# A change to a kernel

A Trainium2 kernel in Tile. Each change is traced through the code before it is run; then its result is given, and at the end why.

## The inputs

From the reference program:

~~~python
kernel_name = 'mk_prb_d2_jaxref_r8_4517a7'
~~~

The reference program's inputs, by name, type and shape:

~~~text
L0_attn_h: float32 [16, 256, 128]
L0_attn_Wqvk: float32 [128, 384]
L0_attn_Wo: float32 [128, 128]
L0_ffn_router_w: float32 [8, 128]
L0_ffn_router_b: float32 [8]
L0_ffn_W: float32 [8, 128, 256]
L0_ffn_V: float32 [8, 128, 256]
L0_ffn_W_out: float32 [8, 256, 128]
L1_attn_Wq: float32 [8, 16, 16]
L1_attn_Wk: float32 [8, 16, 16]
L1_attn_Wv: float32 [8, 16, 16]
L1_attn_W1: float32 [128, 128]
L1_attn_W2: float32 [128, 128]
L1_attn_gn_w: float32 [128]
L1_attn_gn_b: float32 [128]
L1_ffn_Wr: float32 [128, 8]
L1_ffn_br: float32 [8]
L1_ffn_W1: float32 [8, 128, 512]
L1_ffn_b1: float32 [8, 512]
L1_ffn_W2: float32 [8, 512, 128]
L1_ffn_b2: float32 [8, 128]
~~~

## The kernel

This version passes the check below. Parts that the changes do not touch are left out, as marked.

~~~python
import math
from contextlib import ExitStack, nullcontext
import numpy as np
import concourse.bass as bass
import concourse.tile as tile
from concourse import mybir
from concourse.masks import make_identity
from concourse._compat import with_exitstack
F32 = mybir.dt.float32
BF16 = mybir.dt.bfloat16
I32 = mybir.dt.int32
AF = mybir.ActivationFunctionType
ALU = mybir.AluOpType
AX = mybir.AxisListType
PSUM = bass.MemoryType.PSUM
DRAM = bass.MemoryType.DRAM
P = 128
EPS = 1e-5
NEG = -1.0e30
H0 = 16
E = 8
CAP = 256
NSLOT = E * CAP
DH = 256
H1 = 8
FF = 512
NFC = FF // P
TOP_P = 0.8
# ... lines 29 to 54 left out
):
    nc = tc.nc
    B, S, D = h.shape
    N = B * S
    NT = N // P
    NBLK = NT // 4
# ... lines 61 to 63 left out
    const = ctx.enter_context(tc.tile_pool(name="const", bufs=1))
    xpool = ctx.enter_context(tc.tile_pool(name="xpool", bufs=1))
    w1pool = ctx.enter_context(tc.tile_pool(name="w1pool", bufs=1))
    dram = ctx.enter_context(tc.tile_pool(name="dram", bufs=1, space=DRAM))
    def bc(ap, shape):
        return ap.to_broadcast(list(shape))
    def tt(o, a, b, op, eng=None):
        (eng or nc.vector).tensor_tensor(o, a, b, op)
    x = xpool.tile([P, NT, D], F32)
    wqvk_sb = w1pool.tile([P, 3 * D], F32)
# ... lines 74 to 77 left out
    ident = const.tile([P, P], F32)
    make_identity(nc, ident)
    ident_bf = const.tile([P, P], BF16)
    nc.vector.tensor_copy(ident_bf, ident)
    ones = const.tile([P, P], F32)
    nc.vector.memset(ones, 1.0)
    before = const.tile([P, P], F32)
    nc.gpsimd.affine_select(
        out=before, in_=ones, compare_op=ALU.is_gt, fill=0.0, base=0, pattern=[[1, P]], channel_multiplier=-1
    )
    cmask = const.tile([P, 4, P], BF16)
    nc.vector.memset(cmask, 0.0)
    nc.gpsimd.affine_select(
        out=cmask, in_=cmask, compare_op=ALU.is_ge, fill=NEG, base=0, pattern=[[0, 4], [-1, P]], channel_multiplier=1
    )
    hm16 = const.tile([P, 2], F32)
    nc.vector.tensor_reduce(hm16, ident.rearrange("p (g j r) -> p j g r", g=4, j=2), AX.XY, ALU.add)
    blk16 = const.tile([P, H1], F32)
    nc.vector.tensor_reduce(blk16, ident.rearrange("p (h r) -> p h r", h=H1), AX.X, ALU.add)
    lower = const.tile([P, E, E], BF16)
    lower_eq = const.tile([P, E, E], BF16)
    for m, cmp in ((lower, ALU.is_gt), (lower_eq, ALU.is_ge)):
        nc.vector.memset(m, 1.0)
        nc.gpsimd.affine_select(
            out=m, in_=m, compare_op=cmp, fill=0.0, base=0, pattern=[[1, E], [-1, E]], channel_multiplier=0
        )
    ebase = const.tile([P, E], F32)
    nc.gpsimd.iota(ebase, pattern=[[CAP, E]], base=0, channel_multiplier=0, allow_small_or_imprecise_dtypes=True)
    carry = const.tile([P, E, NT], F32)
    nc.vector.memset(carry, 1.0)
    nc.vector.memset(carry[:, :, 0:1], 0.0)
    WR = D + 2
    xbufs = [dram.tile([NSLOT, WR], F32, name=f"xbuf{k}") for k in range(2)]
    ybuf = dram.tile([NSLOT + 1, D], F32)
    big = ctx.enter_context(tc.tile_pool(name="big", bufs=1))
    wk = ctx.enter_context(tc.tile_pool(name="wk", bufs=2))
    ps = ctx.enter_context(tc.tile_pool(name="ps", bufs=8, space=PSUM))
    def bank(shape, name="sc"):
        return ps.tile(shape, F32, tag="sc", name=name)
    chain = {"on": False, "last": None}
    def pe(ins):
        if chain["on"] and chain["last"] is not None:
            tc.add_manual_dep(
                ins.ins,
                chain["last"].name,
                mybir.DependencyInfo(mybir.DependencyClass.NoSync, mybir.DependencyReason.DATA),
                reason="order",
            )
        chain["last"] = ins.ins
        return ins
    def matmul(*args, **kw):
        return pe(nc.tensor.matmul(*args, **kw))
    def transpose(*args):
        return pe(nc.tensor.transpose(*args))
    xnw = big.tile([P, NT, WR], F32, tag="xnw")
    xnT = big.tile([P, N], F32)
    def ln_stats(mv, t, k):
        st = wk.tile([P, 6], F32, tag="lnst", bufs=4, name="st")
        nc.vector.bn_stats(st, x[:, t, :])
        nc.vector.bn_aggr(mv[:, k, :], st)
    def rsqrt_of(o, var):
        nc.vector.tensor_scalar(o, var, EPS, None, ALU.add)
        nc.scalar.activation(o, o, AF.Sqrt)
        nc.vector.reciprocal(o, o)
    def normalize(o, t, mv, rstd, k):
        nc.vector.tensor_scalar(o, x[:, t, :], mv[:, k, 0:1], rstd[:, k : k + 1], ALU.subtract, ALU.mult)
    mv0 = big.tile([P, NT, 2], F32)
    rstd0 = big.tile([P, NT], F32)
    def transpose0(i):
        pT = bank([P, 4, P], "pT")
        for k in range(4):
            t = 4 * i + k
            normalize(xnw[:, t, 0:D], t, mv0, rstd0, t)
            transpose(pT[:, k, :], xnw[:, t, 0:D], ident)
        nc.scalar.copy(xnT[:, 512 * i : 512 * i + 512], pT.rearrange("p k n -> p (k n)"))
    wqk = w1pool.tile([P, 2, 2, P], F32)
    nc.gpsimd.memset(wqk, 0.0)
    r32 = w1pool.tile([P, 32], F32)
    nc.vector.tensor_reduce(r32, ident.rearrange("p (j r) -> p r j", j=4), AX.X, ALU.add)
    km = w1pool.tile([P, 2], F32)
    nc.vector.tensor_reduce(km, r32[:, 0:16].rearrange("p (a r) -> p a r", a=2), AX.X, ALU.add)
    qm = w1pool.tile([P, 2], F32)
    nc.vector.tensor_scalar(qm, km, 1.0 / math.sqrt(D), None, ALU.mult)
    kone = r32[:, 16:17]
    spread = w1pool.tile([H0, H0, 8], F32)
    nc.vector.tensor_copy(spread, bc(ident[0:H0, 0:H0].unsqueeze(2), [H0, H0, 8]))
    for t in range(8):
        ln_stats(mv0, t, t)
# ... lines 166 to 174 left out
    wo_sb = w1pool.tile([P, D], F32)
# ... lines 176 to 180 left out
    rw_sb = w1pool.tile([E, D], F32)
    nc.sync.dma_start(rw_sb, router_w)
    rb_sb = w1pool.tile([P, E], F32)
    nc.sync.dma_start(rb_sb, router_b.partition_broadcast(P))
    zeros = wk.tile([P, 8 * WR], F32, tag="pt0", name="zeros")
    nc.gpsimd.memset(zeros, 0.0)
    for xbuf in xbufs:
        for q in range(2):
            half = xbuf[q * NSLOT // 2 : (q + 1) * NSLOT // 2, :]
            nc.sync.dma_start(half.rearrange("(p r) d -> p (r d)", p=P), zeros)
    nc.sync.dma_start(ybuf[NSLOT : NSLOT + 1, :], zeros[0:1, 0:D])
    WV_sb = big.tile([P, 2, E, DH], F32, tag="WV")
    nc.sync.dma_start(WV_sb[:, 0], W.rearrange("e d f -> d e f"))
    nc.sync.dma_start(WV_sb[:, 1], V.rearrange("e d f -> d e f"))
    Wout_sb = big.tile([P, E, DH // P, D], F32)
    nc.sync.dma_start(Wout_sb, W_out.rearrange("e (c p) d -> p e c d", p=P))
    wst = w1pool.tile([P, 3, 16], F32)
    for i, wsrc in enumerate((Wq, Wk, Wv)):
        nc.sync.dma_start(wst[:, i, :], wsrc.rearrange("h d e -> (h d) e"))
    rW1_sb = w1pool.tile([P, D], F32)
    nc.sync.dma_start(rW1_sb, rW1)
    rW2_sb = w1pool.tile([P, D], F32)
    nc.sync.dma_start(rW2_sb, rW2)
    gnw_sb = w1pool.tile([P, 1], F32)
    nc.sync.dma_start(gnw_sb, gn_w.unsqueeze(1))
    gnb_sb = w1pool.tile([P, 1], F32)
    nc.sync.dma_start(gnb_sb, gn_b.unsqueeze(1))
    wr_sb = w1pool.tile([P, E], F32)
    nc.sync.dma_start(wr_sb, Wr)
    br_sb = w1pool.tile([P, E], F32)
    nc.sync.dma_start(br_sb, br.partition_broadcast(P))
    b1_sb = w1pool.tile([E * NFC, P], F32)
    nc.sync.dma_start(b1_sb, fb1.rearrange("e (c p) -> (e c) p", p=P))
    b2_sb = w1pool.tile([E, D], F32)
    nc.sync.dma_start(b2_sb, fb2)
    def project(n):
        cols = slice(S * n, S * n + S)
        kU = wk.tile([P, 2, S], F32, tag="kU", name="kU")
        qM = wk.tile([P, 2, 2, S], F32, tag="qM", name="qM")
        pq = bank([P, 2, S], "pq")
        pk = bank([P, 2, S], "pk")
        for m, o in ((0, pq), (1, pk)):
            for s in range(2):
                matmul(o[:, s, :], lhsT=wqk[:, m, s, :], rhs=xnT[:, cols], start=True, stop=True)
        for a in range(2):
            nc.scalar.activation(qM[:, :, a, :], pq, AF.Copy, scale=qm[:, a : a + 1])
        nc.vector.tensor_scalar(kU, pk, kone, None, ALU.add)
        pv = bank([P, 2, P], "pv")
        for t in range(2):
# ... lines 230 to 236 left out
        va = wk.tile([P, 2, 8, 32], F32, tag="va", bufs=3, name="va")
        va4 = va.rearrange("p k h (d a) -> p (k h) d a", a=4)
        nc.gpsimd.memset(va4[:, :, :, 2:4], 1.0)
        nc.vector.tensor_copy(va4[:, :, :, 0:2], pv.rearrange("p k (h a d) -> p (k h) d a", a=2, d=8))
        return kU, qM, va
    def top(ops, u, js, nm):
        kU, qM, _ = ops
        banks = {j: bank([P, 512], "top") for j in js}
        todo = {j: [] for j in js}
        for j in js:
            r = slice(32 * j, 32 * j + 32)
            if u == 0:
                matmul(banks[j], lhsT=ident_bf, rhs=cmask.rearrange("p j k -> p (j k)"), start=True, stop=True)
# ... lines 250 to 253 left out
            else:
# ... lines 255 to 257 left out
                for a in range(2):
                    todo[j].append((out[:, a], qM[r, s, a, P:S], kU[r, s, :], False, S))
        def after():
            for j in js:
                if u == 0:
                    o = nm[:, 0].rearrange("p (h j) -> p h j", j=4)[:, :, j]
                    i = banks[j].rearrange("p (a k) -> p a k", k=P)
                else:
                    o = nm[:, 1].rearrange("p (h j) -> p h j", j=4)[:, 2 * u - 2 : 2 * u, j]
                    i = banks[j].rearrange("p (a k) -> p a k", a=2)
                nc.vector.tensor_reduce(o, i, AX.X, ALU.max, negate=True)
        return todo, after
    def top_rows(ops, nm):
        qM = ops[1]
        pm = bank([16, S], "pm")
        for c in range(2):
            transpose(pm[:, c * P : c * P + P], nm[:, c, :], ident)
        mT = wk.tile([16, S], F32, tag="mT", name="mT")
        nc.vector.tensor_copy(mT, pm)
        for s in range(2):
            for a in range(2):
                h0 = 8 * s + 4 * a
                nc.sync.dma_start(qM[16:P:32, s, a, :], mT[h0 : h0 + 4, :])
    def weights(ops, u, js, pts):
        kU, qM, _ = ops
        if u not in pts:
            pts[u] = wk.tile([P, 4, 512], F32, tag="pt1" if u == 0 else "pt0", bufs=1 if u == 0 else 2, name="pt")
# ... lines 285 to 287 left out
        for j in js:
# ... lines 289 to 293 left out
            else:
                s = u - 1
                todo[j].append((banks[j], kU[r, s, 0:P], qM[r, s].rearrange("p a k -> p (a k)"), True, 2 * S))
        def after():
            for j in js:
                nc.scalar.activation(pt[:, j, :], banks[j], AF.Exp)
            diag = pt[:, js[0] : js[0] + 2, :]
            if u == 0:
                diag, m = diag.rearrange("p j (a q) -> p (j a) q", q=P), 8
            else:
                diag, m = diag.rearrange("p j (a q) -> p (j a) q", q=S)[:, :, 0:P], 4
            return nc.gpsimd.affine_select(
                out=diag,
                in_=diag,
                compare_op=ALU.is_ge,
                fill=0.0,
                base=0,
                pattern=[[0, m], [1, P]],
                channel_multiplier=-1,
            )
        return todo, after
    def together(*parts):
        todo = {}
        for t, _ in parts:
            todo.update(t)
        sent = dict.fromkeys(todo, 0)
        while any(todo.values()):
            j = min((k for k in todo if todo[k]), key=lambda k: sent[k])
            out, lhsT, rhs, start, n = todo[j].pop(0)
            matmul(out, lhsT=lhsT, rhs=rhs, start=start, stop=True, skip_group_check=True)
            sent[j] += n
        return [after() for _, after in parts]
    def values(ops, s, pts, num, dd):
        va = ops[2]
        av = bank([P, 2, S], "av")
        for j in range(4):
            matmul(
# ... lines 331 to 333 left out
                start=True,
                stop=False,
            )
        for j in range(4):
            matmul(
                av[32 * j : 32 * j + 32, :, P:S],
                lhsT=va[:, 1, 4 * s + j, :],
                rhs=pts[0][:, j, 256 * s : 256 * s + 256].rearrange("p (a q) -> p a q", a=2),
                start=False,
                stop=True,
            )
        sv = wk.tile([P, 2, S], F32, tag="sv", name="sv")
        nc.scalar.copy(sv, av)
        nc.sync.dma_start(dd[8 * s : 8 * s + 8, :].rearrange("(a j) q -> j a q", a=2), sv[2:P:32, :, :])
        for a in range(2):
            r = slice(64 * s + 32 * a, 64 * s + 32 * a + 32)
            nc.sync.dma_start(num[r, :], sv[a:P:4, a, :])
    def denominators(dd):
        dc = wk.tile([P, 32], F32, tag="dc", name="dc")
        nc.sync.dma_start(dc, dd.rearrange("r (c q) -> (r c) q", q=32))
        dr = wk.tile([P, 32], F32, tag="dr", name="dr")
        nc.vector.reciprocal(dr, dc)
        di = dram.tile([H0, S], F32, tag="di", bufs=3, name="di")
        nc.sync.dma_start(di.rearrange("r (c q) -> (r c) q", q=32), dr)
        den = wk.tile([H0, S], F32, tag="den", name="den")
        nc.sync.dma_start(den, di)
        return den
    def divide(num, den):
        pd = bank([P, S], "pd")
        matmul(pd, lhsT=spread.rearrange("r g d -> r (g d)"), rhs=den, start=True, stop=True)
        wv = wk.tile([P, S], F32, tag="wv", name="wv")
        tt(wv, num, pd, ALU.mult)
        return wv
    def project_out(n, wv):
        po = bank([P, 2, P], "po")
        for c in range(2):
            matmul(po[:, c, :], lhsT=wv[:, c * P : c * P + P], rhs=wo_sb, start=True, stop=True)
        t = 2 * n
        tt(x[:, t : t + 2, :], po, x[:, t : t + 2, :], ALU.add)
    idx = big.tile([P, 2, NT], I32)
    def pairwise(v, tie, nt, tags):
        vj = bc(v.unsqueeze(2), [P, nt, E, E])
        vi = bc(v.unsqueeze(3), [P, nt, E, E])
        g = wk.tile([P, nt, E, E], BF16, tag=tags[0], name="pw_g")
        q = wk.tile([P, nt, E * E], BF16, tag=tags[1], name="pw_q")
        q4 = q.rearrange("p t (i j) -> p t i j", i=E)
        tt(g, vj, vi, ALU.is_gt)
        tt(q4, vj, vi, ALU.is_equal)
        tt(q, q, bc(tie.rearrange("p i j -> p (i j)").unsqueeze(1), [P, nt, E * E]), ALU.mult)
        tt(g, g, q4, ALU.add)
        return g
    def route():
        rwT = w1pool.tile([P, E], F32)
        prw = bank([P, 512], "prw")
        transpose(prw[:, 0:E], rw_sb, ident[0:E, 0:E])
        nc.vector.tensor_copy(rwT, prw[:, 0:E])
        plog = bank([P, NT, E], "plog")
        for t in range(NT):
            matmul(plog[:, t, :], lhsT=xnT[:, t * P : t * P + P], rhs=rwT, start=True, stop=True)
        ra = wk.tile([P, 4, NT, E], F32, tag="qTm", name="ra")
        rb = wk.tile([P, 4, NT, E], F32, tag="qTm", name="rb")
        lg, rank, asg, pr = (ra[:, k] for k in range(4))
        pos, slot, oh = (rb[:, k] for k in range(3))
        tt(lg, plog, bc(rb_sb.unsqueeze(1), [P, NT, E]), ALU.add)
        yield
        g = pairwise(lg, lower, NT, ("s", "s"))
        yield
        nc.vector.tensor_reduce(rank, g, AX.X, ALU.add)
        nc.vector.tensor_scalar(asg, rank, 1.5, None, ALU.is_lt)
        for _ in range(4):
            yield
        pcnt = bank([P, 2, NT * E], "pcnt")
        asg_f = asg.rearrange("p t e -> p (t e)")
        matmul(pcnt[:, 0, :], lhsT=before, rhs=asg_f, start=True, stop=True)
        matmul(pcnt[:, 1, :], lhsT=ones, rhs=asg_f, start=True, stop=True)
        tot = wk.tile([P, E, NT], F32, tag="qs", name="tot")
        nc.vector.tensor_copy(tot, pcnt[:, 1, :].rearrange("p (t e) -> p e t", e=E))
        run = wk.tile([P, E, NT], F32, tag="qs", name="run")
        nc.vector.tensor_tensor_scan(
            run.rearrange("p e t -> p (e t)"),
            carry.rearrange("p e t -> p (e t)"),
            tot.rearrange("p e t -> p (e t)"),
            0.0,
            ALU.mult,
            ALU.add,
        )
        tt(run, run, tot, ALU.subtract)
        tt(pos, pcnt[:, 0, :].rearrange("p (t e) -> p t e", e=E), run.rearrange("p e t -> p t e"), ALU.add)
        tt(slot, pos, bc(ebase.unsqueeze(1), [P, NT, E]), ALU.add)
        yield
        val = wk.tile([P, 2, NT], F32, tag="rt", bufs=6, name="val")
        kept = wk.tile([P, 2, NT], F32, tag="rt", bufs=6, name="kept")
        for k in range(2):
            nc.vector.tensor_scalar(oh, rank, float(k), None, ALU.is_equal)
            pk = wk.tile([P, NT], F32, tag="pk", name="pk")
            sk = wk.tile([P, NT], F32, tag="sk", name="sk")
            for o, src in ((pk, pos), (sk, slot), (val[:, k, :], lg)):
                tt(pr, oh, src, ALU.mult)
                nc.vector.tensor_reduce(o, pr, AX.X, ALU.add)
            nc.vector.tensor_scalar(kept[:, k, :], pk, CAP - 0.5, None, ALU.is_lt)
            nc.vector.scalar_tensor_tensor(sk, sk, float(-NSLOT), kept[:, k, :], ALU.add, ALU.mult)
            nc.vector.tensor_scalar(idx[:, k, :], sk, float(NSLOT), None, ALU.add)
            yield
        ed = wk.tile([P, NT], F32, tag="rt", bufs=6, name="ed")
        tt(ed, val[:, 1, :], val[:, 0, :], ALU.subtract)
        nc.scalar.activation(ed, ed, AF.Exp)
        w0 = wk.tile([P, NT], F32, tag="rt", bufs=6, name="w0")
        nc.vector.tensor_scalar(w0, ed, 1.0, None, ALU.add)
        nc.vector.reciprocal(w0, w0)
        tt(ed, ed, w0, ALU.mult)
        for k, w in ((0, w0), (1, ed)):
            tt(xnw[:, :, D + k], w, kept[:, k, :], ALU.mult)
    def scatter(t, k):
        nc.gpsimd.indirect_dma_start(
            out=xbufs[k],
            out_offset=bass.IndirectOffsetOnAxis(ap=idx[:, k, t : t + 1], axis=0),
            in_=xnw[:, t, :],
            in_offset=None,
            bounds_check=NSLOT - 1,
            oob_is_err=False,
        )
    held = {}
    def expert_a(e):
        xk = wk.tile([P, 2, 2, WR], F32, tag="qTm", name="xk")
        for k in range(2):
            nc.sync.dma_start(xk[:, k], xbufs[k][e * CAP : (e + 1) * CAP, :].rearrange("(c p) d -> p c d", p=P))
        xs = wk.tile([P, 2, D], F32, tag="qs", name="xs")
        tt(xs, xk[:, 0, :, 0:D], xk[:, 1, :, 0:D], ALU.add)
        ws = wk.tile([P, 2], F32, tag="ws", bufs=4, name="ws")
        tt(ws, xk[:, 0, :, D], xk[:, 1, :, D + 1], ALU.add)
        pxs = bank([P, CAP], "pxs")
        for c in range(2):
            transpose(pxs[:, c * P : c * P + P], xs[:, c, :], ident)
        xsT = wk.tile([P, CAP], F32, tag="sq", name="xsT")
        nc.vector.tensor_copy(xsT, pxs)
        held[e] = [ws, xsT]
    def expert_b(e):
        xsT = held[e].pop()
        pb = bank([P, 2, CAP], "pb")
        pa = bank([P, 2, CAP], "pa")
        for o, w in ((pb, 1), (pa, 0)):
            for f in range(2):
                matmul(o[:, f, :], lhsT=WV_sb[:, w, e, f * P : f * P + P], rhs=xsT, start=True, stop=True)
        sb = wk.tile([P, 2, CAP], F32, tag="kT", name="sb")
        nc.scalar.activation(sb, pb, AF.Silu)
        hT = wk.tile([P, 2, CAP], F32, tag="s", name="ehT")
        tt(hT, pa, sb, ALU.mult)
        held[e].append(hT)
    def expert_c(e):
        ws, hT = held.pop(e)
        py = bank([P, 2, D], "py")
        for c in range(2):
            for f in range(2):
                matmul(
                    py[:, c, :],
                    lhsT=hT[:, f, c * P : c * P + P],
                    rhs=Wout_sb[:, e, f, :],
                    start=(f == 0),
                    stop=(f == 1),
                )
        ys = wk.tile([P, 2, D], F32, tag="rg", name="ys")
        for c in range(2):
            nc.scalar.activation(ys[:, c, :], py[:, c, :], AF.Copy, scale=ws[:, c : c + 1])
        nc.sync.dma_start(ybuf[e * CAP : (e + 1) * CAP, :].rearrange("(c p) d -> p c d", p=P), ys)
    def experts():
        for e in range(E + 2):
            if 0 <= e - 2:
                expert_c(e - 2)
            if 0 <= e - 1 < E:
                expert_b(e - 1)
            if e < E:
                expert_a(e)
            yield
    def combine(t, k):
        nc.gpsimd.indirect_dma_start(
            out=x[:, t, :],
            out_offset=None,
            in_=ybuf,
            in_offset=bass.IndirectOffsetOnAxis(ap=idx[:, k, t : t + 1], axis=0),
            compute_op=ALU.add,
        )
    lin = np.linspace(np.log(1.0 / 512.0), np.log(1.0 / 32.0), H1)
    gammas = (1.0 - np.exp(lin)).astype(np.float32)
    lng = [float(np.log(np.float64(g))) for g in gammas]
    decay = w1pool.tile([P, H1, P], F32)
    kdec = w1pool.tile([P, H1], F32)
    qdec = w1pool.tile([P, P], F32)
    wqk1 = w1pool.tile([P, 2, H1, 16], F32)
    wtok = w1pool.tile([P, 2 * D + E], F32)
    avg = w1pool.tile([P, H1], F32)
    b1T = w1pool.tile([P, E * NFC], F32)
    vms = [w1pool.tile([P, 2, 4, 4, 16], F32, name=f"vm{k}") for k in range(3)]
    prob = big.tile([P, NT, E], F32)
    gate = big.tile([P, NT, E], F32)
    retd = [dram.tile([P, 512], F32, name=f"retd{i}") for i in range(NBLK)]
    gstd = [dram.tile([H1, 512], F32, name=f"gstd{i}") for i in range(NBLK)]
    def prepare1():
        dist = wk.tile([P, P], F32, tag="ks", name="dist")
        nc.gpsimd.iota(dist, pattern=[[1, P]], base=0, channel_multiplier=-1, allow_small_or_imprecise_dtypes=True)
        for hd in range(H1):
            nc.scalar.activation(decay[:, hd, :], dist, AF.Exp, scale=lng[hd])
        nc.gpsimd.affine_select(
            out=decay,
            in_=decay,
            compare_op=ALU.is_ge,
            fill=0.0,
            base=0,
            pattern=[[0, H1], [1, P]],
            channel_multiplier=-1,
        )
        back = w1pool.tile([P, 1], F32)
        nc.gpsimd.iota(
            back, pattern=[[0, 1]], base=P - 1, channel_multiplier=-1, allow_small_or_imprecise_dtypes=True
        )
        lrow = w1pool.tile([P, H1], F32)
        for hd in range(H1):
            nc.gpsimd.memset(lrow[:, hd : hd + 1], lng[hd])
        nc.scalar.activation(kdec, lrow, AF.Exp, scale=back)
        tt(lrow, lrow, blk16, ALU.mult)
        lcol = w1pool.tile([P, 1], F32)
        nc.vector.tensor_reduce(lcol, lrow, AX.X, ALU.add)
        ahead = wk.tile([P, P], F32, tag="st", name="ahead")
        nc.gpsimd.iota(ahead, pattern=[[1, P]], base=1, channel_multiplier=0, allow_small_or_imprecise_dtypes=True)
        nc.scalar.activation(qdec, ahead, AF.Exp, scale=lcol)
        vmean = w1pool.tile([P, 1], F32)
        nc.vector.tensor_reduce(vmean, wst[:, 2, :], AX.X, ALU.add)
        nc.vector.tensor_scalar(vmean, vmean, 1.0 / 16.0, None, ALU.mult)
        nc.vector.tensor_scalar(wst[:, 2, :], wst[:, 2, :], vmean, None, ALU.subtract)
        for o, i in ((wqk1[:, 0], 0), (wqk1[:, 1], 1), (wtok[:, 0:D], 2), (wtok[:, D + E : 2 * D + E], 1)):
            if i == 2 or o.shape[1] != H1:
                o = o.rearrange("p (h e) -> p h e", h=H1)
            tt(
                o,
                bc(wst[:, i, :].unsqueeze(1), [P, H1, 16]),
                bc(blk16.unsqueeze(2), [P, H1, 16]),
                ALU.mult,
            )
        nc.vector.tensor_copy(wtok[:, D : D + E], wr_sb)
        nc.vector.tensor_scalar(avg, blk16, 1.0 / 16.0, None, ALU.mult)
        pb1 = bank([P, E * NFC], "pb1")
        transpose(pb1, b1_sb, ident[0 : E * NFC, 0 : E * NFC])
        nc.vector.tensor_copy(b1T, pb1)
        for vm in vms:
            nc.gpsimd.memset(vm, 0.0)
    def norm1(i):
        mv = wk.tile([P, 4, 2], F32, tag="mv1", name="mv1")
        for k in range(4):
            ln_stats(mv, 4 * i + k, k)
        rstd = wk.tile([P, 4], F32, tag="rstd1", name="rstd1")
        rsqrt_of(rstd, mv[:, :, 1])
        xn1 = wk.tile([P, 4, D], F32, tag="xn1", bufs=1, name="xn1")
        for k in range(4):
            normalize(xn1[:, k, :], 4 * i + k, mv, rstd, k)
        return xn1
    def transpose1(i, xn1):
        pT = bank([P, 4, P], "pT")
        for k in range(4):
            transpose(pT[:, k, :], xn1[:, k, :], ident)
        nc.scalar.copy(xnT[:, 512 * i : 512 * i + 512], pT.rearrange("p k n -> p (k n)"))
    def retention_in(i):
# ... lines 594 to 596 left out
        qTm = wk.tile([P, 2, 512], F32, tag="qTm", name="qTm")
        nc.scalar.activation(qTm[:, 0, :], pq, AF.Copy, scale=hm16[:, 0:1])
        nc.scalar.activation(qTm[:, 1, :], pq, AF.Copy, scale=hm16[:, 1:2])
        qs = wk.tile([P, 2, P], F32, tag="qs", name="qs")
        tt(qs, pq.rearrange("p (b c n) -> p b c n", b=2, c=2)[:, :, 1], bc(qdec.unsqueeze(1), [P, 2, P]), ALU.mult)
        pk = bank([P, 512], "pk1")
        matmul(pk, lhsT=wqk1[:, 1].rearrange("p h e -> p (h e)"), rhs=xnT[:, cols], start=True, stop=True)
        kT = wk.tile([P, 512], F32, tag="kT", name="kT")
        nc.scalar.copy(kT, pk)
        return qTm, qs, kT
    def scores1(n, ops1):
        qTm, _, kT = ops1
        b0 = (n % 2) * S
        s = wk.tile([P, 4, 2, 2, P], F32, tag="s", name="s")
# ... lines 611 to 623 left out
    def tokens(n):
# ... lines 625 to 630 left out
        ks = wk.tile([P, H1, 16], F32, tag="ks", name="ks")
# ... lines 632 to 641 left out
    def state(tok):
        vm, ks = tok
        pst = bank([P, 4, 2, 16], "pst")
        matmul(
            pst, lhsT=ks.rearrange("p h d -> p (h d)"), rhs=vm[:, 0, :, 0:4:3, :], start=True, stop=True
        )
        st = wk.tile([P, H1, 16], F32, tag="st", name="st1")
        tt(st, pst.rearrange("p j a e -> p (j a) e"), bc(blk16.unsqueeze(2), [P, H1, 16]), ALU.mult)
        return vm, st
    def retained(n, ops1, s, tok, rg):
        _, qs, _ = ops1
# ... lines 653 to 673 left out
        half = slice((n % 2) * S, (n % 2) * S + S)
        sq = wk.tile([P, S], F32, tag="sq", name="sq")
        nc.scalar.activation(sq, pret, AF.Square)
        nc.scalar.copy(rg[:, half], pret)
        return sq
    def variance(n, sq, pvar):
        matmul(pvar[:, (n % 2) * S : (n % 2) * S + S], lhsT=avg, rhs=sq, start=True, stop=True)
    def group_std(i, rg, pvar):
        nc.sync.dma_start(retd[i], rg)
        v8 = wk.tile([H1, 512], F32, tag="v8", bufs=1, name="v8")
        nc.scalar.copy(v8, pvar)
        dv = dram.tile([H1, 512], F32, tag="dv", bufs=2, name="dv")
        nc.sync.dma_start(dv, v8)
        vc = wk.tile([P, 32], F32, tag="vc", name="vc")
        nc.sync.dma_start(vc, dv.rearrange("r (c q) -> (r c) q", q=32))
        rsqrt_of(vc, vc)
        nc.sync.dma_start(gstd[i].rearrange("r (c q) -> (r c) q", q=32), vc)
    def gates(i):
        p = prob[:, 4 * i : 4 * i + 4, :]
        red = wk.tile([P, 4], F32, tag="red", name="red")
        nc.vector.tensor_reduce(red, p, AX.X, ALU.max)
        tt(p, p, bc(red.unsqueeze(2), [P, 4, E]), ALU.subtract)
        nc.scalar.activation(p, p, AF.Exp)
        nc.vector.tensor_reduce(red, p, AX.X, ALU.add)
        nc.vector.reciprocal(red, red)
        tt(p, p, bc(red.unsqueeze(2), [P, 4, E]), ALU.mult)
        g = pairwise(p, lower_eq, 4, ("pw_g", "pw_q"))
        cnt = wk.tile([P, 4, E], F32, tag="cnt", name="cnt")
        nc.vector.tensor_reduce(cnt, g, AX.X, ALU.add)
        gp = wk.tile([P, 4, E, E], F32, tag="gp", bufs=1, name="gp")
        tt(gp, g, bc(p.unsqueeze(2), [P, 4, E, E]), ALU.mult)
        cum = wk.tile([P, 4, E], F32, tag="cum", name="cum")
        nc.vector.tensor_reduce(cum, gp, AX.X, ALU.add)
        nc.vector.tensor_scalar(cum, cum, TOP_P, None, ALU.is_lt)
        nc.vector.tensor_scalar(cnt, cnt, 1.5, None, ALU.is_lt)
        tt(cum, cum, cnt, ALU.max)
        tt(gate[:, 4 * i : 4 * i + 4, :], p, cum, ALU.mult)
    def layer1(i):
        xn1 = norm1(i)
        yield
        transpose1(i, xn1)
        yield
        ops1 = retention_in(i)
        rg = wk.tile([P, 512], F32, tag="rg", name="rg")
        yield
        s0 = scores1(2 * i, ops1)
        tok0 = tokens(2 * i)
        yield
        tok0 = state(tok0)
        tok1 = tokens(2 * i + 1)
        yield
        s1 = scores1(2 * i + 1, ops1)
        tok1 = state(tok1)
        yield
        sq0 = retained(2 * i, ops1, s0, tok0, rg)
        yield
        sq1 = retained(2 * i + 1, ops1, s1, tok1, rg)
        pvar = bank([H1, 512], "pvar")
        variance(2 * i, sq0, pvar)
        yield
        gates(i)
        variance(2 * i + 1, sq1, pvar)
        group_std(i, rg, pvar)
    def norms0():
        for t in range(8, NT):
            ln_stats(mv0, t, t)
            if t % 8 == 7:
                yield
        rsqrt_of(rstd0[:, 8:NT], mv0[:, 8:NT, 1])
        for i in range(2, NBLK):
            transpose0(i)
            yield
    def scatters():
        for t in range(NT):
            for k in range(2):
                scatter(t, k)
            yield
    def combines(i):
        for k in range(2):
            for t in range(4 * i, 4 * i + 4, 2):
                combine(t, k)
                combine(t + 1, k)
                yield
    def one(f):
        f()
        yield
    def load1():
        for q in range(4):
            es = slice(2 * q, 2 * q + 2)
            nc.sync.dma_start(fW1_sb[:, es, :], fW1[es].rearrange("e d f -> d e f"))
            nc.sync.dma_start(fW2_sb[:, es, :, :], fW2[es].rearrange("e (c p) d -> p e c d", p=P))
    NF = 8
    def after(portion, *gens):
        return [portion, [g for g in gens]]
    beside = [
        after(0, norms0(), route(), scatters()),
        after(7 * NF - 2, experts(), one(prepare1)),
    ]
    beside += [after((8 + i) * NF, combines(i)) for i in range(NBLK)]
    beside += [after((8 + i) * NF + 7, layer1(i)) for i in range(NBLK - 1)]
    at = {"portion": 0}
    def fill(select=None):
        with tc.issue_after(select.ins) if select is not None else nullcontext():
            for start, gens in beside:
                while gens and start <= at["portion"]:
                    try:
                        next(gens[0])
                        break
                    except StopIteration:
                        gens.pop(0)
        at["portion"] += 1
    ops = {}
# ... lines 786 to 788 left out
    for n in range(B):
        maxima[n] = None
    maxima[0] = wk.tile([P, 2, 16], F32, tag="nm", name="nm")
    for u in range(3):
        together(top(ops[0], u, (0, 1), maxima[0]), top(ops[0], u, (2, 3), maxima[0]))
    top_rows(ops[0], maxima[0])
    chain["on"] = True
    chain["last"] = None
    prev = None
    fW1_sb = fW2_sb = None
    for n in range(B):
        pts = {}
        num = wk.tile([P, S], F32, tag="num", name="num")
        dd = dram.tile([H0, S], F32, tag="dd", bufs=3, name="dd")
        if n + 1 < B:
            maxima[n + 1] = wk.tile([P, 2, 16], F32, tag="nm", name="nm")
# ... lines 805 to 813 left out
        if n + 1 < B:
            top_rows(ops[n + 1], maxima[n + 1])
        if prev is not None:
            wv = divide(*prev)
        values(ops[n], 1, pts, num, dd)
        fill()
        if prev is not None:
            project_out(n - 1, wv)
        prev = num, denominators(dd)
        fill()
        if n == 8:
            fW1_sb = big.tile([P, E, FF], F32, tag="WV", name="fW1_sb")
            fW2_sb = big.tile([P, E, NFC, D], F32, tag="xnw", name="fW2_sb")
            load1()
    chain["on"] = False
    for _, gens in beside:
        for g in gens:
            for _ in g:
                pass
    project_out(B - 1, divide(*prev))
    for _ in layer1(NBLK - 1):
        pass
    for i in range(NBLK):
        cols = slice(512 * i, 512 * i + 512)
        xb = x[:, 4 * i : 4 * i + 4, :]
        rb = wk.tile([P, 512], F32, tag="rg", name="rb")
        nc.sync.dma_start(rb, retd[i])
        gs = wk.tile([P, 512], F32, tag="va", bufs=3, name="gs")
# ... lines 842 to 845 left out
        si = wk.tile([P, 512], F32, tag="kT", name="si")
        nc.scalar.activation(si, pg, AF.Silu)
        rT = wk.tile([P, 512], F32, tag="kU", name="rT")
# ... lines 849 to 853 left out
        gT = wk.tile([E, 4, P], F32, tag="sv", name="gT")
# ... lines 855 to 860 left out
        for e in range(E):
            hT = wk.tile([P, NFC, 512], F32, tag="pt0", name="hT")
# ... lines 863 to 886 left out
_INS = [
# ... lines 888 to 909 left out
_OUTS = [((16, 256, 128), "float32")]
def kernel(**inputs):
# ... lines 912 to 915 left out
    for name in _INS:
        a = np.ascontiguousarray(inputs[name])
        arrays[f"in_{name}_dram"] = a
        args.append(
            nc.dram_tensor(f"in_{name}_dram", a.shape, mybir.dt.from_np(a.dtype), kind="ExternalInput").ap()
        )
    for i, (shape, dtype) in enumerate(_OUTS):
        dt = mybir.dt.from_np(np.dtype(dtype))
        args.append(nc.dram_tensor(f"out_{i}_dram", shape, dt, kind="ExternalOutput").ap())
# ... lines 925 to 930 left out
~~~

## The check

Each version is built for the chip and then run in the instruction-level simulator with its race detector on. The run must end, and the outputs must be finite and agree with the reference within bounds. A version can fail by a data race, a semaphore race, a deadlock, NaN or inf, wrong values, a read of memory that it has not written, or a refusal by the build. The simulator fills memory that was never written with NaN and refuses most reads of bytes that still belong to an earlier tile. Tile gives a tile its slot at its first write; tiles of one tag take their slots in the order in which the code first writes them, while other ready work may be reordered; a deadlock over slots is found when the kernel is built.

## Change 1, to the kernel above

~~~diff
--- before.py
+++ after.py
@@ -20,7 +20,7 @@
 H0 = 16
 E = 8
 CAP = 256
-NSLOT = E * CAP
+NCH = CAP // 128
 DH = 256
 H1 = 8
 FF = 512
@@ -101,14 +101,27 @@
         nc.gpsimd.affine_select(
             out=m, in_=m, compare_op=cmp, fill=0.0, base=0, pattern=[[1, E], [-1, E]], channel_multiplier=0
         )
-    ebase = const.tile([P, E], F32)
-    nc.gpsimd.iota(ebase, pattern=[[CAP, E]], base=0, channel_multiplier=0, allow_small_or_imprecise_dtypes=True)
+    eid = const.tile([P, E], F32)
+    nc.gpsimd.iota(eid, pattern=[[1, E]], base=0, channel_multiplier=0, allow_small_or_imprecise_dtypes=True)
+    slots = const.tile([P, CAP], F32)
+    nc.gpsimd.iota(slots, pattern=[[1, CAP]], base=0, channel_multiplier=0, allow_small_or_imprecise_dtypes=True)
+    slotc = const.tile([P, NCH], F32)
+    nc.gpsimd.iota(slotc, pattern=[[P, NCH]], base=0, channel_multiplier=1, allow_small_or_imprecise_dtypes=True)
+    tile0 = const.tile([P, 1], F32)
+    for j in range(4):
+        nc.gpsimd.iota(
+            tile0[32 * j : 32 * j + 32],
+            pattern=[[0, 1]],
+            base=0,
+            channel_multiplier=P,
+            allow_small_or_imprecise_dtypes=True,
+        )
     carry = const.tile([P, E, NT], F32)
     nc.vector.memset(carry, 1.0)
     nc.vector.memset(carry[:, :, 0:1], 0.0)
-    WR = D + 2
-    xbufs = [dram.tile([NSLOT, WR], F32, name=f"xbuf{k}") for k in range(2)]
-    ybuf = dram.tile([NSLOT + 1, D], F32)
+    WR = D + E + 1
+    xtab = dram.tile([N + 1, WR], F32)
+    ytab = dram.tile([2 * (N + 1), D], F32)
     big = ctx.enter_context(tc.tile_pool(name="big", bufs=1))
     wk = ctx.enter_context(tc.tile_pool(name="wk", bufs=2))
     ps = ctx.enter_context(tc.tile_pool(name="ps", bufs=8, space=PSUM))
@@ -182,13 +195,13 @@
     nc.sync.dma_start(rw_sb, router_w)
     rb_sb = w1pool.tile([P, E], F32)
     nc.sync.dma_start(rb_sb, router_b.partition_broadcast(P))
-    zeros = wk.tile([P, 8 * WR], F32, tag="pt0", name="zeros")
+    zeros = wk.tile([P, 8 * D], F32, tag="pt0", name="zeros")
     nc.gpsimd.memset(zeros, 0.0)
-    for xbuf in xbufs:
-        for q in range(2):
-            half = xbuf[q * NSLOT // 2 : (q + 1) * NSLOT // 2, :]
-            nc.sync.dma_start(half.rearrange("(p r) d -> p (r d)", p=P), zeros)
-    nc.sync.dma_start(ybuf[NSLOT : NSLOT + 1, :], zeros[0:1, 0:D])
+    nc.sync.dma_start(xtab[N : N + 1, :], zeros[0:1, 0:WR])
+    for k in range(2):
+        for q in range(4):
+            r = k * (N + 1) + q * N // 4
+            nc.sync.dma_start(ytab[r : r + N // 4, :].rearrange("(p r) d -> p (r d)", p=P), zeros)
     WV_sb = big.tile([P, 2, E, DH], F32, tag="WV")
     nc.sync.dma_start(WV_sb[:, 0], W.rearrange("e d f -> d e f"))
     nc.sync.dma_start(WV_sb[:, 1], V.rearrange("e d f -> d e f"))
@@ -370,7 +383,8 @@
             matmul(po[:, c, :], lhsT=wv[:, c * P : c * P + P], rhs=wo_sb, start=True, stop=True)
         t = 2 * n
         tt(x[:, t : t + 2, :], po, x[:, t : t + 2, :], ALU.add)
-    idx = big.tile([P, 2, NT], I32)
+    idx = big.tile([P, E, NCH], I32)
+    idx_f = big.tile([P, E, NCH], F32)
     def pairwise(v, tie, nt, tags):
         vj = bc(v.unsqueeze(2), [P, nt, E, E])
         vi = bc(v.unsqueeze(3), [P, nt, E, E])
@@ -392,81 +406,128 @@
             matmul(plog[:, t, :], lhsT=xnT[:, t * P : t * P + P], rhs=rwT, start=True, stop=True)
         ra = wk.tile([P, 4, NT, E], F32, tag="qTm", name="ra")
         rb = wk.tile([P, 4, NT, E], F32, tag="qTm", name="rb")
-        lg, rank, asg, pr = (ra[:, k] for k in range(4))
-        pos, slot, oh = (rb[:, k] for k in range(3))
+        lg, rank, first, second = (ra[:, k] for k in range(4))
+        pr = rb[:, 0]
+        asg = rb[:, 1].rearrange("p t e -> p (t e)").rearrange("p (e t) -> p e t", e=E)
         tt(lg, plog, bc(rb_sb.unsqueeze(1), [P, NT, E]), ALU.add)
         yield
         g = pairwise(lg, lower, NT, ("s", "s"))
         yield
         nc.vector.tensor_reduce(rank, g, AX.X, ALU.add)
-        nc.vector.tensor_scalar(asg, rank, 1.5, None, ALU.is_lt)
-        for _ in range(4):
-            yield
-        pcnt = bank([P, 2, NT * E], "pcnt")
-        asg_f = asg.rearrange("p t e -> p (t e)")
-        matmul(pcnt[:, 0, :], lhsT=before, rhs=asg_f, start=True, stop=True)
-        matmul(pcnt[:, 1, :], lhsT=ones, rhs=asg_f, start=True, stop=True)
-        tot = wk.tile([P, E, NT], F32, tag="qs", name="tot")
-        nc.vector.tensor_copy(tot, pcnt[:, 1, :].rearrange("p (t e) -> p e t", e=E))
-        run = wk.tile([P, E, NT], F32, tag="qs", name="run")
-        nc.vector.tensor_tensor_scan(
-            run.rearrange("p e t -> p (e t)"),
-            carry.rearrange("p e t -> p (e t)"),
-            tot.rearrange("p e t -> p (e t)"),
-            0.0,
-            ALU.mult,
-            ALU.add,
-        )
-        tt(run, run, tot, ALU.subtract)
-        tt(pos, pcnt[:, 0, :].rearrange("p (t e) -> p t e", e=E), run.rearrange("p e t -> p t e"), ALU.add)
-        tt(slot, pos, bc(ebase.unsqueeze(1), [P, NT, E]), ALU.add)
-        yield
-        val = wk.tile([P, 2, NT], F32, tag="rt", bufs=6, name="val")
-        kept = wk.tile([P, 2, NT], F32, tag="rt", bufs=6, name="kept")
-        for k in range(2):
-            nc.vector.tensor_scalar(oh, rank, float(k), None, ALU.is_equal)
-            pk = wk.tile([P, NT], F32, tag="pk", name="pk")
-            sk = wk.tile([P, NT], F32, tag="sk", name="sk")
-            for o, src in ((pk, pos), (sk, slot), (val[:, k, :], lg)):
-                tt(pr, oh, src, ALU.mult)
-                nc.vector.tensor_reduce(o, pr, AX.X, ALU.add)
-            nc.vector.tensor_scalar(kept[:, k, :], pk, CAP - 0.5, None, ALU.is_lt)
-            nc.vector.scalar_tensor_tensor(sk, sk, float(-NSLOT), kept[:, k, :], ALU.add, ALU.mult)
-            nc.vector.tensor_scalar(idx[:, k, :], sk, float(NSLOT), None, ALU.add)
-            yield
-        ed = wk.tile([P, NT], F32, tag="rt", bufs=6, name="ed")
+        nc.vector.tensor_scalar(asg.rearrange("p e t -> p t e"), rank, 1.5, None, ALU.is_lt)
+        yield
+        yield from search(asg)
+        val = wk.tile([P, 2, NT], F32, tag="rt", bufs=3, name="val")
+        nc.vector.tensor_scalar(first, rank, 0.0, None, ALU.is_equal)
+        nc.vector.tensor_scalar(second, rank, 1.0, None, ALU.is_equal)
+        nc.vector.tensor_reduce(val[:, 0, :], lg, AX.X, ALU.max)
+        tt(pr, second, lg, ALU.mult)
+        nc.vector.tensor_reduce(val[:, 1, :], pr, AX.X, ALU.add)
+        tt(pr, second, bc(eid.unsqueeze(1), [P, NT, E]), ALU.mult)
+        nc.vector.tensor_reduce(xnw[:, :, D + E], pr, AX.X, ALU.add)
+        ed = wk.tile([P, NT], F32, tag="rt", bufs=3, name="ed")
         tt(ed, val[:, 1, :], val[:, 0, :], ALU.subtract)
         nc.scalar.activation(ed, ed, AF.Exp)
-        w0 = wk.tile([P, NT], F32, tag="rt", bufs=6, name="w0")
+        yield
+        w0 = wk.tile([P, NT], F32, tag="rt", bufs=3, name="w0")
         nc.vector.tensor_scalar(w0, ed, 1.0, None, ALU.add)
         nc.vector.reciprocal(w0, w0)
         tt(ed, ed, w0, ALU.mult)
-        for k, w in ((0, w0), (1, ed)):
-            tt(xnw[:, :, D + k], w, kept[:, k, :], ALU.mult)
-    def scatter(t, k):
-        nc.gpsimd.indirect_dma_start(
-            out=xbufs[k],
-            out_offset=bass.IndirectOffsetOnAxis(ap=idx[:, k, t : t + 1], axis=0),
-            in_=xnw[:, t, :],
-            in_offset=None,
-            bounds_check=NSLOT - 1,
-            oob_is_err=False,
-        )
+        tt(first, first, bc(w0.unsqueeze(2), [P, NT, E]), ALU.mult)
+        tt(second, second, bc(ed.unsqueeze(2), [P, NT, E]), ALU.mult)
+        tt(xnw[:, :, D : D + E], first, second, ALU.add)
+        table = xtab[0:N, :].rearrange("(t p) d -> p t d", p=P)
+        for q in range(8):
+            ts = slice(4 * q, 4 * q + 4)
+            nc.sync.dma_start(table[:, ts, :], xnw[:, ts, :])
+        yield
+    def search(asg):
+        pcnt = bank([P, 2, E * NT], "pcnt")
+        asg_f = asg.rearrange("p e t -> p (e t)")
+        matmul(pcnt[:, 0, :], lhsT=before, rhs=asg_f, start=True, stop=True)
+        matmul(pcnt[:, 1, :], lhsT=ones, rhs=asg_f, start=True, stop=True)
+        tot = wk.tile([P, E * NT], F32, tag="qs", name="tot")
+        nc.vector.tensor_copy(tot, pcnt[:, 1, :])
+        run = wk.tile([P, E, NT], F32, tag="s", name="run")
+        run_f = run.rearrange("p e t -> p (e t)")
+        nc.vector.tensor_tensor_scan(run_f, carry.rearrange("p e t -> p (e t)"), tot, 0.0, ALU.mult, ALU.add)
+        tt(tot, run_f, tot, ALU.subtract)
+        come = wk.tile([P, E * NT], F32, tag="qs", name="come")
+        tt(come, pcnt[:, 0, :], tot, ALU.add)
+        tt(come, come, asg_f, ALU.add)
+        yield
+        pcT = bank([P, 512], "pcT")
+        for h in range(2):
+            transpose(pcT[:, h * P : h * P + P], come[:, h * P : h * P + P], ident)
+            matmul(
+                pcT[:, 2 * P + h : 2 * P + h + 1],
+                lhsT=tot[0:1, h * P : h * P + P],
+                rhs=ones[0:1, 0:1],
+                start=True,
+                stop=True,
+                skip_group_check=True,
+            )
+        by = wk.tile([P, 2, P], F32, tag="sq", name="by")
+        nc.vector.tensor_copy(by, pcT[:, 0 : 2 * P].rearrange("p (h k) -> p h k", h=2))
+        lim = wk.tile([P, 4], F32, tag="lim", bufs=1, name="lim")
+        nc.vector.tensor_copy(lim[:, 0:2], pcT[:, 2 * P : 2 * P + 2])
+        nc.vector.tensor_copy(lim[:, 2:4], by[:, :, P - 1])
+        within = wk.tile([P, 2, CAP], F32, tag="kT", name="within")
+        for h in range(2):
+            nc.vector.tensor_scalar(within[:, h, :], slots, lim[:, h : h + 1], None, ALU.is_ge)
+            nc.vector.scalar_tensor_tensor(
+                within[:, h, :], slots, lim[:, 2 + h : 3 + h], within[:, h, :], ALU.is_lt, ALU.mult
+            )
+        for h in range(2):
+            nc.vector.tensor_copy(by[:, h, P - 1 : P], tile0)
+        yield
+        for e in range(E):
+            pw = bank([P, NCH, P], "pw")
+            r = slice(32 * (e % 4), 32 * (e % 4) + 32)
+            for c in range(NCH):
+                matmul(
+                    pw[:, c, :],
+                    lhsT=within[r, e // 4, c * P : c * P + P],
+                    rhs=by[r, e // 4, :],
+                    start=True,
+                    stop=True,
+                )
+            leq = wk.tile([P, NCH, P - 1], BF16, tag="rg", name="leq")
+            tt(leq, pw[:, :, 0 : P - 1], bc(slotc.unsqueeze(2), [P, NCH, P - 1]), ALU.is_le)
+            nc.vector.tensor_reduce(idx_f[:, e, :], leq, AX.X, ALU.add)
+            tt(idx_f[:, e, :], idx_f[:, e, :], pw[:, :, P - 1], ALU.add)
+            if e % 4 == 3:
+                yield
+        void = wk.tile([P, E, NCH], F32, tag="void", bufs=1, name="void")
+        tt(void, bc(slotc.unsqueeze(1), [P, E, NCH]), bc(run[:, :, NT - 1 : NT], [P, E, NCH]), ALU.is_ge)
+        nc.vector.scalar_tensor_tensor(idx_f, void, float(N - (P - 1)), idx_f, ALU.mult, ALU.add)
+        nc.vector.tensor_copy(idx, idx_f)
+        yield
     held = {}
+    def gather(e):
+        xk = wk.tile([P, NCH, WR], F32, tag="qTm", name="xk")
+        for c in range(NCH):
+            nc.gpsimd.indirect_dma_start(
+                out=xk[:, c, :],
+                out_offset=None,
+                in_=xtab,
+                in_offset=bass.IndirectOffsetOnAxis(ap=idx[:, e, c : c + 1], axis=0),
+            )
+        held[e] = [xk]
     def expert_a(e):
-        xk = wk.tile([P, 2, 2, WR], F32, tag="qTm", name="xk")
-        for k in range(2):
-            nc.sync.dma_start(xk[:, k], xbufs[k][e * CAP : (e + 1) * CAP, :].rearrange("(c p) d -> p c d", p=P))
-        xs = wk.tile([P, 2, D], F32, tag="qs", name="xs")
-        tt(xs, xk[:, 0, :, 0:D], xk[:, 1, :, 0:D], ALU.add)
-        ws = wk.tile([P, 2], F32, tag="ws", bufs=4, name="ws")
-        tt(ws, xk[:, 0, :, D], xk[:, 1, :, D + 1], ALU.add)
+        xk = held[e].pop()
+        ws = wk.tile([P, NCH], F32, tag="ws", bufs=4, name="ws")
+        nc.vector.tensor_copy(ws, xk[:, :, D + e])
+        to = wk.tile([P, NCH], I32, tag="to", bufs=4, name="to")
+        snd = wk.tile([P, NCH], F32, tag="snd", bufs=2, name="snd")
+        nc.vector.tensor_scalar(snd, xk[:, :, D + E], float(e), float(N + 1), ALU.is_equal, ALU.mult)
+        tt(to, snd, idx_f[:, e, :], ALU.add)
         pxs = bank([P, CAP], "pxs")
-        for c in range(2):
-            transpose(pxs[:, c * P : c * P + P], xs[:, c, :], ident)
+        for c in range(NCH):
+            transpose(pxs[:, c * P : c * P + P], xk[:, c, 0:D], ident)
         xsT = wk.tile([P, CAP], F32, tag="sq", name="xsT")
         nc.vector.tensor_copy(xsT, pxs)
-        held[e] = [ws, xsT]
+        held[e] = [to, ws, xsT]
     def expert_b(e):
         xsT = held[e].pop()
         pb = bank([P, 2, CAP], "pb")
@@ -480,7 +541,7 @@
         tt(hT, pa, sb, ALU.mult)
         held[e].append(hT)
     def expert_c(e):
-        ws, hT = held.pop(e)
+        to, ws, hT = held.pop(e)
         py = bank([P, 2, D], "py")
         for c in range(2):
             for f in range(2):
@@ -494,24 +555,35 @@
         ys = wk.tile([P, 2, D], F32, tag="rg", name="ys")
         for c in range(2):
             nc.scalar.activation(ys[:, c, :], py[:, c, :], AF.Copy, scale=ws[:, c : c + 1])
-        nc.sync.dma_start(ybuf[e * CAP : (e + 1) * CAP, :].rearrange("(c p) d -> p c d", p=P), ys)
+        for c in range(NCH):
+            nc.gpsimd.indirect_dma_start(
+                out=ytab,
+                out_offset=bass.IndirectOffsetOnAxis(ap=to[:, c : c + 1], axis=0),
+                in_=ys[:, c, :],
+                in_offset=None,
+            )
     def experts():
-        for e in range(E + 2):
-            if 0 <= e - 2:
-                expert_c(e - 2)
+        for e in range(E + 3):
+            if 0 <= e - 3:
+                expert_c(e - 3)
+            if 0 <= e - 2 < E:
+                expert_b(e - 2)
             if 0 <= e - 1 < E:
-                expert_b(e - 1)
+                expert_a(e - 1)
             if e < E:
-                expert_a(e)
+                gather(e)
             yield
-    def combine(t, k):
-        nc.gpsimd.indirect_dma_start(
-            out=x[:, t, :],
-            out_offset=None,
-            in_=ybuf,
-            in_offset=bass.IndirectOffsetOnAxis(ap=idx[:, k, t : t + 1], axis=0),
-            compute_op=ALU.add,
-        )
+    def combine(i):
+        for k in range(2):
+            r = k * (N + 1) + 512 * i
+            ym = wk.tile([P, 4, D], F32, tag="ym", name="ym")
+            nc.sync.dma_start(ym, ytab[r : r + 512, :].rearrange("(t p) d -> p t d", p=P))
+            held["y", i, k] = ym
+        yield
+        yield
+        for k in range(2):
+            tt(x[:, 4 * i : 4 * i + 4, :], x[:, 4 * i : 4 * i + 4, :], held.pop(("y", i, k)), ALU.add)
+            yield
     lin = np.linspace(np.log(1.0 / 512.0), np.log(1.0 / 32.0), H1)
     gammas = (1.0 - np.exp(lin)).astype(np.float32)
     lng = [float(np.log(np.float64(g))) for g in gammas]
@@ -743,17 +815,6 @@
         for i in range(2, NBLK):
             transpose0(i)
             yield
-    def scatters():
-        for t in range(NT):
-            for k in range(2):
-                scatter(t, k)
-            yield
-    def combines(i):
-        for k in range(2):
-            for t in range(4 * i, 4 * i + 4, 2):
-                combine(t, k)
-                combine(t + 1, k)
-                yield
     def one(f):
         f()
         yield
@@ -766,10 +827,10 @@
     def after(portion, *gens):
         return [portion, [g for g in gens]]
     beside = [
-        after(0, norms0(), route(), scatters()),
-        after(7 * NF - 2, experts(), one(prepare1)),
+        after(0, norms0(), route()),
+        after(4 * NF, experts(), one(prepare1)),
     ]
-    beside += [after((8 + i) * NF, combines(i)) for i in range(NBLK)]
+    beside += [after((8 + i) * NF, combine(i)) for i in range(NBLK)]
     beside += [after((8 + i) * NF + 7, layer1(i)) for i in range(NBLK - 1)]
     at = {"portion": 0}
     def fill(select=None):
~~~

### Trace

1. The diff in order.
- Constants: `NSLOT` goes; `NCH` = 2.
- const pool: `ebase` goes; `eid`, `slots` [P,256], `slotc`, `tile0` arrive.
- DRAM: `xbufs` and `ybuf` give way to `xtab` [4097,137] and `ytab` [8194,128]; `WR` 130 to 137 widens `xnw`.
- Zero fills: `zeros` is [P,1024] in tag pt0; one xtab row and eight ytab pieces.
- `idx` becomes [P,E,2], with `idx_f`.
- `route`: new weights, table write, `search` (tags qs, s, sq, kT, rg, lim, void; banks pcnt, pcT, pw).
- Experts: `gather`, one more pipeline stage, tags to and snd, scatter into `ytab`.
- `combine(i)` loads tag ym and adds to `x`. Scatters go; experts start at portion 32.

2. Old names. Do `NSLOT`, `xbufs`, `ybuf`, `ebase`, `scatters` or `combines` survive in printed code? Every printed use is in a removed line. `tile0`, `slots`, `slotc` and `eid` are written by iota at setup. `tile0` is written in four 32-partition pieces with base 0, meant as 128·t inside each piece. That needs the channel count to start at the operand's first partition; the Trainium skill does not say. The rest of the arithmetic depends on that intent.

3. Counts. `asg` is (e t): 256 columns. `pcnt` is 512 fp32, one bank. `carry` is 0 at t=0, so `run` is the inclusive per-expert total by tile; `tot` then becomes the exclusive one. `come` = earlier tokens in tile + `tot` + own flag, the inclusive count. Only one PSUM input enters each vector operation.

4. Transposed half h holds rows (e%4)·32+t. The K=1 matmul puts `tot[0, row]` in column 256+h. pcT uses 258 of 512 columns, and every write has its own start, so cleared bits harm no later accumulation. `lim[:, 2:4]` copies `by[:, :, P-1]` before `tile0` overwrites it; Tile tracks that write after read.

5. Slots by hand. Expert 0, with tile 0 holding 30 tokens: slot 0 lies in [0,30), so `pw` selects row 0 and `leq` counts tokens whose inclusive count is 0, which is the first token's position. Slot 29 counts up to the thirtieth token. If that token is 127, all 127 compared columns pass and the result is 127. Slot 30 moves to tile 1 and adds 128. Slot 255 works the same. A void slot has a zero row: 127 columns pass, tile 0, and `void` adds 4096-127, giving 4096. Counts are below 4097, exact in fp32 and unharmed by bf16, since `leq` holds only 0 and 1 and is summed to F32.

6. Row tiles. Could K=32 matmuls from different row tiles meet in one bank? Both c values for an expert use rows 32·(e%4); each e takes its own `bank`. A reused bank passes through the vector reads of its earlier tile. In pcT the K=128 transposes and K=1 matmuls start at row 0; the printed u == 0 path also uses full-height work in a bank from the same pool. The skill's collision needs different row tiles of one tiling mode, which is not this case.

7. Table contents. Are all 137 columns written? `normalize` gives 0:128, `tt(xnw[:, :, D : D + E], ...)` gives 128:136, and the second-choice reduce gives 136. Tiles 0 to 7 need normalisation in left-out lines 166-174, as mv0 and `transpose0` suggest. Row 4096 comes from `zeros`. Token t·128+p matches `"(t p) d -> p t d"`.

8. Scatter bounds. First-choice token: `to` = token. Second-choice: token+4097. A void row has column 136 = 0, so expert 0 sends it to 4096+4097 = 8193, the last legal row; others send it to 4096. Thus 8194 rows suffice. Duplicate targets in one DMA: the skill says one lands. Both void rows are outside `r : r + 512`, whose last range ends at 8193 exclusive, so the arbitrary winner is never read. Real tokens are unique per expert, and the k halves separate their two choices. Overflow tokens keep zeros.

9. Initialisation and order. Fill pieces for k=0 cover 0..4095, for k=1 4097..8192. Each is 1024 rows = 128 partitions × 8, matching `zeros`. Combine reads exactly those. Scatter after fill, scatter after scatter and reads after scatter all name the DRAM tile `ytab`; Tile supplies completion waits. Does gather precede the table write? Norms occupy portions 0-8, route 9-18, experts begin at 32 and take 11 portions to 42.

10. Slots. ra and rb fill qTm until route ends at 18; xk first arrives at 32. `run` takes a slot of tag s after pairwise's g and q; nothing else takes s before the void test. `by` and `within` have no later sq or kT writer until experts. At a middle trip e=5: `expert_c(2)`, `expert_b(3)`, `expert_a(4)`, `gather(5)`. Live ws/to tiles stay at three, below bufs 4; two xk and two xsT suffice. `held` goes [xk], [to,ws,xsT], [to,ws,hT], then popped. WV and xnw are replaced in load1 near portion 72, after their readers.

11. Combine i takes both ym slots, adds k=0 and k=1 by portion 64+8i+3; layer1(i) starts at 64+8i+7. Last: combine(7) at 120, and layer1(7) after the drain. No slot cycle appears. The pool work inside a `fill` that is given a select follows that already traced select, which does not depend on it.

12. Space per partition, bytes. const 5280; xpool 16384; w1pool 20896; big 17536+16384+384+16384+8192+128+2048 = 61056. wk from visible tags: about 108512 (pt0 16384, pt1 8192, s 16384, qM 8192, qTm 8192, va 6144, ym 4096, remainder 40928). Total 212128 against about 212,800. Growth is about 4960. Does it fit? By visible tiles yes, by about 700. New tags in left-out lines could break this; visible tail tiles reuse old tags, but the unseen lines leave this open.

13. Weighing. The index algebra, bounds, initialisation and lifetimes close. The riskiest new access is the void scatter to row 8193, closed by `ytab = dram.tile([2 * (N + 1), D], F32)` and by combine's ranges. Remaining doubt: SBUF space, then the duplicate void rows. The forecast is a pass.

Verdict before the run: it passes the check (chance of passing: 70 in 100).

### Result

The version passed the check.

## Why change 1 passed

A near version failed with a data race:

~~~text
PsumBankConflict: PSUM bank conflict (core 0): PE WRITE(pw_964) and the earlier PE WRITE(pw_964) both use PSUM bank 4, partitions 0-31, and nothing orders them: the earlier instruction is PE instruction #336 and engine PE is only synchronized with PE instructions through #309. PSUM collision: two Tensor Engine matmuls from different row tiles (stationary operands at SBUF partitions 0 and 32, tiling mode 32x128) write the same PSUM bank quadrant (partitions 0-127 and 0-127) without ordering. The PE array runs different row tiles of one tiling mode concurrently; on trn2 this is NRT error 1004 (PSUM_COLLISION) at 4 or more fp32 columns per matmul and silently wrong sums at 1-2 columns.
[cut]
~~~

From that version to this one:

~~~diff
--- before.py
+++ after.py
@@ -482,29 +482,20 @@
             nc.vector.tensor_copy(by[:, h, P - 1 : P], tile0)
         yield
-        leq = wk.tile([P, 2 * NCH, P - 1], BF16, tag="rg", name="leq")
-        for e2 in range(0, E, 2):
-            pw = bank([P, 2, NCH, P], "pw")
-            for k in range(2):
-                r = slice(32 * ((e2 + k) % 4), 32 * ((e2 + k) % 4) + 32)
-                for c in range(NCH):
-                    matmul(
-                        pw[:, k, c, :],
-                        lhsT=within[r, (e2 + k) // 4, c * P : c * P + P],
-                        rhs=by[r, (e2 + k) // 4, :],
-                        start=True,
-                        stop=True,
-                    )
-            pw4 = pw.rearrange("p k c n -> p (k c) n")
-            for k in range(2):
-                tt(
-                    leq[:, k * NCH : k * NCH + NCH, :],
-                    pw[:, k, :, 0 : P - 1],
-                    bc(slotc.unsqueeze(2), [P, NCH, P - 1]),
-                    ALU.is_le,
+        for e in range(E):
+            pw = bank([P, NCH, P], "pw")
+            r = slice(32 * (e % 4), 32 * (e % 4) + 32)
+            for c in range(NCH):
+                matmul(
+                    pw[:, c, :],
+                    lhsT=within[r, e // 4, c * P : c * P + P],
+                    rhs=by[r, e // 4, :],
+                    start=True,
+                    stop=True,
                 )
-            o = idx_f[:, e2 : e2 + 2, :].rearrange("p k c -> p (k c)")
-            nc.vector.tensor_reduce(o, leq, AX.X, ALU.add)
-            tt(o, o, pw4[:, :, P - 1], ALU.add)
-            if e2 % 4 == 2:
+            leq = wk.tile([P, NCH, P - 1], BF16, tag="rg", name="leq")
+            tt(leq, pw[:, :, 0 : P - 1], bc(slotc.unsqueeze(2), [P, NCH, P - 1]), ALU.is_le)
+            nc.vector.tensor_reduce(idx_f[:, e, :], leq, AX.X, ALU.add)
+            tt(idx_f[:, e, :], idx_f[:, e, :], pw[:, :, P - 1], ALU.add)
+            if e % 4 == 3:
                 yield
         void = wk.tile([P, E, NCH], F32, tag="void", bufs=1, name="void")
~~~

The easiest place to break is `search`, where each expert's K=32 matmuls take operands from partitions `32 * (e % 4)`. Experts 0 to 3 therefore use four different PE row tiles. In this version `pw = bank([P, NCH, P], "pw")` is taken inside `for e in range(E)`, and both `c` matmuls use the same `r`. So one `pw` tile is written from one row tile only. When its bank comes round again, the vector reads of `pw` stand between the old and new writes.

The near version took `bank([P, 2, NCH, P], "pw")`, 512 fp32 or one whole bank, for two experts. At `e2 = 0` the writes to `pw[:, 0]` came from partition 0 and those to `pw[:, 1]` from partition 32. The message names exactly this: `pw_964`, stationary operands at partitions 0 and 32, tiling mode 32x128, nothing ordering them. Disjoint columns did not help.

The deciding rule is in the message and in the Trainium skill's page on PSUM: different row tiles of one tiling mode must not write one bank and quadrant together. The skill reports error 1004 on trn2 for this, or silently wrong sums for very narrow matmuls. Tile does not prevent it, because it gives two TensorE writes queue order only.

The trace in hindsight. Step 6 decided it: "each e takes its own `bank`", with both `c` values on one row range.

Step 10 is false in "Live ws/to tiles stay at three". At e=5, `expert_c(2)` pops before `expert_a(4)` adds, so `held` carries two such pairs, experts 3 and 4. Its conclusion about bufs 4 stands.

The other figures recounted agree: growth 4960, `big` 61056, `w1pool` 20896, route in portions 9 to 18.

Step 12 left the space open because of unseen lines, step 2 left the channel count of `tile0` open, and step 7 inferred lines 166-174. The pass settles these for the build and simulator. For the values, the duplicate void rows inside one DMA close on the code, since `combine` never reads rows 4096 and 8193. A chip run of this version: not run.

To carry over. When small-K matmuls read operands from different 32-partition groups, check that outputs of different row tiles of one tiling mode never share a PSUM bank and quadrant without ordering, even in disjoint columns; give each such row tile its own PSUM tile.
